# A change to a kernel

A Trainium2 kernel in raw Bass. Each change is traced through the code before it is run; then its result is given, and at the end why.

## The reference

~~~python
import numpy as np
import jax
import jax.numpy as jnp
def _softmax(x, axis=-1):
    return jax.nn.softmax(x, axis=axis)
def _gelu(x):
    return jax.nn.gelu(x, approximate=True)
def _silu(x):
    return jax.nn.silu(x)
def _sigmoid(x):
    return jax.nn.sigmoid(x)
def _layernorm(x, axis=-1, eps=1e-05):
    m = jnp.mean(x, axis=axis, keepdims=True)
    v = jnp.var(x, axis=axis, keepdims=True)
    return (x - m) / jnp.sqrt(v + eps)
def _scatter_add(tgt, idx, src, axis=0):
    return tgt.at[idx].add(src)
def _segment_sum(src, seg, n):
    return jax.ops.segment_sum(src, seg, n)
kernel_name = 'mk_macaron_d1_jaxref_r8_7b8864'
def setup_inputs(seed: int=0):
    np.random.seed(seed)
    _w = jnp.asarray
    def _L0_attn_setup():
        import jax, jax.numpy as jnp
        import numpy as np
        B, S, E, H, G = (2, 256, 256, 16, 4)
        D = E // H
        key = jax.random.key(seed)
        ks = jax.random.split(key, 7)
        scale = 1.0 / np.sqrt(E)
        x = jax.random.normal(ks[0], (B, S, E), dtype=jnp.float32)
        Wq = jax.random.normal(ks[1], (H, E, D), dtype=jnp.float32) * scale
        bq = jax.random.normal(ks[2], (H, D), dtype=jnp.float32) * 0.02
        Wk = jax.random.normal(ks[3], (G, E, D), dtype=jnp.float32) * scale
        bk = jax.random.normal(ks[4], (G, D), dtype=jnp.float32) * 0.02
        Wv = jax.random.normal(ks[5], (G, E, D), dtype=jnp.float32) * scale
        bv = jax.random.normal(ks[6], (G, D), dtype=jnp.float32) * 0.02
        return {'x': x, 'Wq': Wq, 'bq': bq, 'Wk': Wk, 'bk': bk, 'Wv': Wv, 'bv': bv}
    _L0_attn_in = _L0_attn_setup()
    def _L0_ffn_setup():
        import jax, jax.numpy as jnp
        import numpy as np
        H, I, E = (256, 512, 8)
        B, S = (2, 256)
        key = jax.random.key(seed)
        ks = jax.random.split(key, 5)
        scale = 0.02
        return {'hidden_states': jax.random.normal(ks[0], (B, S, H), dtype=jnp.float32), 'router_w': jax.random.normal(ks[1], (H, E), dtype=jnp.float32) * scale, 'gate_w': jax.random.normal(ks[2], (E, H, I), dtype=jnp.float32) * scale, 'up_w': jax.random.normal(ks[3], (E, H, I), dtype=jnp.float32) * scale, 'down_w': jax.random.normal(ks[4], (E, I, H), dtype=jnp.float32) * scale}
    _L0_ffn_in = _L0_ffn_setup()
    _d = {'L0_attn_x': _L0_attn_in['x'], 'L0_attn_Wq': _L0_attn_in['Wq'], 'L0_attn_bq': _L0_attn_in['bq'], 'L0_attn_Wk': _L0_attn_in['Wk'], 'L0_attn_bk': _L0_attn_in['bk'], 'L0_attn_Wv': _L0_attn_in['Wv'], 'L0_attn_bv': _L0_attn_in['bv'], 'L0_ffn_router_w': _L0_ffn_in['router_w'], 'L0_ffn_gate_w': _L0_ffn_in['gate_w'], 'L0_ffn_up_w': _L0_ffn_in['up_w'], 'L0_ffn_down_w': _L0_ffn_in['down_w']}
    _x0 = _d['L0_attn_x']
    _d['L0_attn_x'] = jax.random.normal(jax.random.fold_in(jax.random.key(seed), 1), (8, 256, 256), dtype=_x0.dtype)
    del _x0
    return _d
def reference(L0_attn_x, L0_attn_Wq, L0_attn_bq, L0_attn_Wk, L0_attn_bk, L0_attn_Wv, L0_attn_bv, L0_ffn_router_w, L0_ffn_gate_w, L0_ffn_up_w, L0_ffn_down_w):
    def _L0_attn_ref(x, Wq, bq, Wk, bk, Wv, bv):
        import jax, jax.numpy as jnp
        import numpy as np
        B, S, E, H, G = (2, 256, 256, 16, 4)
        D = E // H
        h, e, d = Wq.shape
        g = Wk.shape[0]
        per = h // g
        s = x.shape[1]
        q = jnp.einsum('bse,hed->bhsd', x, Wq) + bq[None, :, None, :]
        kg = jnp.einsum('bse,ged->bgsd', x, Wk) + bk[None, :, None, :]
        vg = jnp.einsum('bse,ged->bgsd', x, Wv) + bv[None, :, None, :]
        k = jnp.repeat(kg, per, axis=1)
        v = jnp.repeat(vg, per, axis=1)
        scores = jnp.einsum('bhqd,bhkd->bhqk', q, k) * (1.0 / np.sqrt(d))
        causal = jnp.triu(jnp.ones((s, s), dtype=bool), k=1)
        scores = jnp.where(causal[None, None, :, :], -jnp.inf, scores)
        attn = jax.nn.softmax(scores, axis=-1)
        out = jnp.einsum('bhqk,bhkd->bhqd', attn, v)
        return out.transpose(0, 2, 1, 3).reshape(x.shape[0], s, h * d)
    def _L0_ffn_ref(hidden_states, router_w, gate_w, up_w, down_w):
        import jax, jax.numpy as jnp
        import numpy as np
        H, I, E = (256, 512, 8)
        B, S = (2, 256)
        hidden_shape = hidden_states.shape
        x = hidden_states.reshape(-1, hidden_shape[-1])
        route = jax.nn.sigmoid(x @ router_w)
        max_ind = jnp.argmax(route, axis=1)
        max_prob = jnp.take_along_axis(route, max_ind[:, None], axis=1)
        out = jnp.zeros_like(x)
        num_experts = gate_w.shape[0]
        for e in range(num_experts):
            mask = (max_ind == e)[:, None]
            h = jax.nn.silu(x @ gate_w[e]) * (x @ up_w[e])
            out = out + jnp.where(mask, h @ down_w[e], 0.0)
        out = out * max_prob
        return out.reshape(hidden_shape)
    x = L0_attn_x
    x = x + 0.5 * _L0_ffn_ref(_layernorm(x, axis=-1), L0_ffn_router_w, L0_ffn_gate_w, L0_ffn_up_w, L0_ffn_down_w)
    x = x + _L0_attn_ref(_layernorm(x, axis=-1), L0_attn_Wq, L0_attn_bq, L0_attn_Wk, L0_attn_bk, L0_attn_Wv, L0_attn_bv)
    x = x + 0.5 * _L0_ffn_ref(_layernorm(x, axis=-1), L0_ffn_router_w, L0_ffn_gate_w, L0_ffn_up_w, L0_ffn_down_w)
    return x
_drawn_inputs = setup_inputs
def setup_inputs(seed=0):
    import zlib
    import numpy as np
    out = dict(_drawn_inputs(seed))
    spreads = {}
    factors = {'L0_attn_bq': 8.0,
     'L0_attn_bk': 8.0,
     'L0_ffn_router_w': 4.376,
     'L0_ffn_gate_w': 4.08,
     'L0_ffn_up_w': 4.045,
     'L0_ffn_down_w': 4.043}
    for name, (base, spread) in spreads.items():
        noise = np.random.default_rng([zlib.crc32(name.encode()), seed]).standard_normal(out[name].shape)
        drawn = base * np.exp(spread * noise) if base else spread * noise
        out[name] = jnp.asarray(drawn.astype(out[name].dtype))
    for name, factor in factors.items():
        out[name] = (out[name] * factor).astype(out[name].dtype)
    return out
~~~

## The kernel

This version passes the check below. Parts that the changes do not touch are left out, as marked.

~~~python
from contextlib import ExitStack
import concourse.bass as bass
import numpy as np
from concourse import mybir
F32 = mybir.dt.float32
BF16 = mybir.dt.bfloat16
I32 = mybir.dt.int32
ALU = mybir.AluOpType
ACT = mybir.ActivationFunctionType
AX = mybir.AxisListType
P = 128
B, S, H = 8, 256, 256
T = B * S
NT = T // P
C = H // P
TB = S // P
NE, I = 8, 512
IC = I // P
BA = 5
TA = TB * BA
# ... lines 21 to 26 left out
NS = 2 * NE + NO
WE = 3 * C * I
NH, NG, D = 16, 4, 16
HG = NH // NG
PAD = 2 * T
EPS = 1e-5
RSQRT_MAGIC = float(0x5F3759DF)
NEG = -1e30
Q_PART = (0, 0, 0, 2, 1, 1)
K_PART = (2, 1, 0, 0, 0, 1)
# ... lines 37 to 42 stand in the diff
FIRST_B = (5, 6)
STAGE = 8
SIDE = (0, 2)
FINAL = B - 1
NQV = 4
LATE = NH // 4 * B - 7
CONST = {"ident": P, "desc": NE, "lower": NE * NE, "srow": NSB, "base": NE, "end": NE, "over": NE, "prow": 1}
CONST_AT = dict(zip(CONST, np.cumsum([0] + list(CONST.values())[:-1]).tolist()))
# ... lines 51 to 57 left out
def tile_of(p):
    return p if p < MIX or p >= NP else 2 * NE if p == MIX else p - 1
# ... lines 60 to 63 left out
def constants():
# ... lines 65 to 70 left out
    put(f, CONST_AT, "ident", np.eye(P))
# ... lines 72 to 88 left out
def macaron(nc, x, wq, bq, wkv, bk, bv, router, wall, constf, constb, onerow,
            out):
    with ExitStack() as ctx:
        def sb(name, shape, dt=F32):
            return ctx.enter_context(nc.sbuf_tensor(name, shape, dt))
        def sem(name):
            return ctx.enter_context(nc.semaphore(name))
        def dram(name, shape, dt=F32):
            return nc.dram_tensor(name, shape, dt).ap()
        rows = dram("rows", (T, H))
        x2d = dram("x2d", (T, H))
        ffn_out = [x2d, out]
        W = sb("W", [P, NE * WE])
        xnrT = sb("xnrT", [P, C, S])
        wr = sb("wr", [P, C, NE])
        wrc = sb("wrc", [P, C, NE])
        wq_s = sb("wq_s", [P, C, NH * D])
        wkv_s = sb("wkv_s", [P, C, 2 * NG * D])
# ... lines 107 to 147 left out
        JV = sb("JV", [P, 2 * 3 * S], BF16)
# ... lines 149 to 153 left out
        ms = sb("ms", [P, 3, NS])
        half = QB * NH * S // 2
        full = QB * (NH + NG) * S // 2
        shapes = (("xt", (NT, H)), ("q32", (2, S)), ("qr", (2, S)), ("qp", (2, 3, S)), ("xn", (2, TB, H)),
                  ("xnT", (2, C, S)), ("PT", (2, 3 * 512)))
# ... lines 159 to 166 left out
        xt, q32, qr, xn, xnT, PT = (views[name] for name in ("xt", "q32", "qr", "xn", "xnT", "PT"))
        PTf = PT.rearrange("p a b -> p (a b)")
# ... lines 169 to 180 left out
        xT, used = part(0, 2, C, P)
        xs, used = part(used, 2, H)
# ... lines 183 to 185 left out
        xg, used = part((QB - 1) * NH * S // 2, XG, H)
        k32 = sb("k32", [NG * D, S])
        kr = sb("kr", [NG * D, S])
        vT = sb("vT", [P, S])
        kp = JV[0:NG * D, 0:2 * 3 * S].rearrange("p (r k s) -> p r k s", r=2, k=3)
        Qs = area[:, 0:half].bitcast(BF16).rearrange("p (r h s) -> p r h s", r=QB, h=NH)
        Ks = area[:, half:full].bitcast(BF16).rearrange("p (r h s) -> p r h s", r=QB, h=NG)
        V = sb("V", [P, VB, TB, NG, 2 * D])
        mxa = sb("mxa", [P, 2, TB, NH])
        nmx = sb("nmx", [P, TB, NH], BF16)
# ... lines 196 to 202 stand in the diff
        at = sb("at", [P, TB, HG * D])
        bank = [ctx.enter_context(nc.psum_tensor(f"bank{i}", [P, 512], F32)) for i in range(8)]
        bankm = bank[6][:, 0:P].bitcast(BF16)
        def cst(name):
            return cf[:, CONST_AT[name]:CONST_AT[name] + CONST[name]]
        def cstb(name):
            return cb[:, CONSTB_AT[name]:CONSTB_AT[name] + CONSTB[name]]
        ident, identb = cst("ident"), cstb("identb")
# ... lines 211 to 220 left out
        s_const = sem("s_const")
        s_one = sem("s_one")
        dve = sem("dve")
        pool = sem("pool")
        s_st = [sem(f"s_st{k}") for k in range(3)]
        s_rs = [sem(f"s_rs{k}") for k in range(3)]
        s_xn = sem("s_xn")
        s_xp = [sem(f"s_xp{k}") for k in range(3)]
# ... lines 229 to 236 stand in the diff
        s_lp = [sem(f"s_lp{l}") for l in range(2)]
        s_ex = [sem(f"s_ex{l}") for l in range(2)]
        s_oh = [sem(f"s_oh{l}") for l in range(2)]
        s_ra = [sem(f"s_ra{l}") for l in range(2)]
        s_ja = [sem(f"s_ja{l}") for l in range(2)]
        s_sa = [sem(f"s_sa{l}") for l in range(2)]
        s_ia = [sem(f"s_ia{l}") for l in range(2)]
# ... lines 244 to 249 left out
        f_g = [[sem(f"f_g{l}_{i}") for i in range(XG)] for l in range(2)]
        f_xl = [sem(f"f_xl{l}") for l in range(2)]
        f_s = [[sem(f"f_s{l}_{i}") for i in range(OB)] for l in range(2)]
        f_xp = [sem(f"f_xp{l}") for l in range(2)]
# ... lines 254 to 290 left out
        LN_GROUPS = (((0, BA), (BA, B)), ((0, 1), (1, 4), (4, 5)))
        def tiles(k, i):
            b0, b1 = LN_GROUPS[k][i]
            return TB * b0, TB * b1
        def ln_sums(k, t, seen):
            if t % TB == 0:
                nc.vector.wait_ge(s_x[t // TB], 16 * (k + 1))
            nc.vector.bn_stats(bn[:, t, :], xt[:, t, :]).then_inc(dve, 1)
            seen[0] += 1
        def ln_stats(k, i, seen):
            t0, t1 = tiles(k, i)
            nc.vector.wait_ge(dve, seen[0])
            for t in range(t0, t1):
                nc.vector.bn_aggr(mv[:, t, :], bn[:, t, :]).then_inc(dve, 1)
            seen[0] += t1 - t0
            nc.vector.wait_ge(dve, seen[0])
            link(nc.vector.tensor_scalar(ve[:, t0:t1], mv[:, t0:t1, 1], EPS, None, ALU.add), seen)
            link(nc.vector.tensor_scalar(hv[:, t0:t1], ve[:, t0:t1].bitcast(I32), 1, None,
                                         ALU.arith_shift_right), seen)
            nc.vector.tensor_scalar(rs[:, t0:t1], hv[:, t0:t1], -1.0, RSQRT_MAGIC,
                                    ALU.mult, ALU.add).then_inc(s_st[k], 1)
# ... lines 312 to 322 left out
        def newton(v, r, n, done, seen, steps=range(3)):
            for step in steps:
                plink(nc.gpsimd.tensor_tensor(n, r, r, ALU.mult), seen)
                plink(nc.gpsimd.tensor_tensor(n, n, v, ALU.mult), seen)
                plink(nc.gpsimd.tensor_scalar(n, n, -0.5, 1.5, ALU.mult, ALU.add), seen)
                last = nc.gpsimd.tensor_tensor(r, r, n, ALU.mult)
# ... lines 329 to 332 left out
        def newton_dve(v, r, n, done, seen, beside=()):
            others = iter(beside)
# ... lines 335 to 342 left out
            for step in range(3):
                then(nc.vector.scalar_tensor_tensor(out=n, in0=r, scalar=-0.5, in1=r,
                                                    op0=ALU.mult, op1=ALU.mult))
                then(nc.vector.tensor_tensor(n, n, v, ALU.mult))
                last = nc.vector.scalar_tensor_tensor(out=r, in0=n, scalar=1.5, in1=r,
                                                      op0=ALU.add, op1=ALU.mult)
                if step < 2:
                    then(last)
            last.then_inc(done, 1)
        def ln_newton(k, i, seen, eng=nc.gpsimd):
            t0, t1 = tiles(k, i)
            v, r, n = ve[:, t0:t1], rsf[:, t0:t1], nw[:, t0:t1]
            eng.wait_ge(s_st[k], i + 1)
# ... lines 356 to 362 stand in the diff
            lo, hi = max(b - 1, 0), b + 5
            if b == FINAL:
                return a[:, B - 2:B]
            if b == 0:
                return a[:, hi:hi + 1]
            return a[:, lo:hi + 1:hi - lo] if hi < B else a[:, lo:lo + 1]
        def round_tiles(b):
# ... lines 370 to 392 left out
        def round_guess(b, seen):
            nc.vector.wait_ge(dve, seen[0])
            nc.vector.tensor_scalar(of_round(rs[:], b), of_round(hv[:], b), -1.0, RSQRT_MAGIC,
                                    ALU.mult, ALU.add).then_inc(s_st[2], 1)
# ... lines 397 to 409 left out
        def ln_apply(b, eng=nc.vector, which=range(TB)):
# ... lines 411 to 415 left out
            for i in which:
                t = TB * b + i
                eng.tensor_scalar(xn[:, b % 2, i, :], xt[:, t, :], mv[:, t, 0:1], rsf[:, t:t + 1],
                                  ALU.subtract, ALU.mult).then_inc(s_xn, 1)
        def ln_transpose(k, b, ps):
# ... lines 421 to 427 left out
            o = ps[:].rearrange("p (c s) -> p c s", c=C)
            for i in range(TB):
                for c in range(C):
                    last = nc.tensor.transpose(o[:, c, i * P:(i + 1) * P],
                                               src[:, i, c * P:(c + 1) * P], ident)
            last.then_inc(s_xp[k], 1)
        def ln_evacuate(k, b, ps):
            nc.scalar.wait_ge(s_xp[k], b + 1)
            dst = xnT[:, b % 2] if k < 2 else xnrT[:]
            nc.scalar.copy(dst, ps[:].rearrange("p (c s) -> p c s", c=C)).then_inc(s_xs[k], 1)
        def centre_pe():
            pe = nc.tensor
            pe.wait_ge(s_wr, 16)
            pe.wait_ge(s_avg, 1)
            for c in range(C):
                last = pe.matmul(bank[5][:, 0:NE], avg, wr[:, c, :], start=(c == 0), stop=(c == C - 1))
            last.then_inc(s_wc, 1)
        def centre_dve():
            v = nc.vector
# ... lines 447 to 473 stand in the diff
            for i in range(TB):
                for c in range(C):
                    last = pe.matmul(ps[:, i * NE:(i + 1) * NE], xnrT[:, c, i * P:(i + 1) * P],
                                     wrc[:, c, :], start=(c == 0), stop=(c == C - 1))
            last.then_inc(s_lp[1], 1)
        def logits_copy(b, ps):
            a = nc.scalar
            a.wait_ge(s_lp[1], b + 1)
            a.copy(lg[:, TB * b:TB * b + TB], ps[:, 0:TB * NE].rearrange("p (t e) -> p t e", e=NE)).then_inc(s_ls, 1)
        def route_scale(l, phase):
            v = nc.vector
            t0, t1 = PHASE_TILES[phase]
# ... lines 486 to 492 stand in the diff
                raw = lg[:, t0:t1]
            v.tensor_tensor(sg[:, t0:t1], raw, rsf[:, t0:t1].unsqueeze(2).to_broadcast([P, t1 - t0, NE]),
                            ALU.mult).then_inc(s_sg[l], 1)
        def route_exp(l, phase):
            a = nc.scalar
            t0, t1 = PHASE_TILES[phase]
            a.wait_ge(s_sg[l], phase + 1)
            a.activation(sg[:, t0:t1], sg[:, t0:t1], ACT.Exp, scale=-1.0).then_inc(s_ex[l], 1)
        def rows_written(eng, phase):
            if phase == 0:
                eng.wait_ge(s_rowa, 16 * BA)
            else:
                eng.wait_ge(s_rowb, 16 * (B - BA))
        def write_rows(eng, b):
            eng.wait_ge(a_x3, NG * (b + 1))
            eng.dma_start(rows[S * b:S * b + S, :].rearrange("(t p) f -> p t f", p=P),
                          xt[:, TB * b:TB * b + TB, :]).then_inc(s_rowa if b < BA else s_rowb, 16)
        def route_choice(l, phase, seen, parts=(0, 1, 2)):
            v = nc.vector
            t0, t1 = PHASE_TILES[phase]
            n = t1 - t0
            sgt, eqt, pmt, payt, prt, valst = (a[:, t0:t1] for a in (sg, eq, pm, pay, pr, vals))
            mxt = payt[:, :, 0]
            desc = cst("desc").unsqueeze(1).to_broadcast([P, n, NE])
            if 0 in parts:
                mark(v.tensor_copy(payt[:, :, 1], mv[:, t0:t1, 0]), seen)
                mark(v.tensor_copy(payt[:, :, 2], rsf[:, t0:t1]), seen)
                v.wait_ge(s_ex[l], phase + 1)
# ... lines 521 to 523 left out
            if 1 in parts:
                link(v.tensor_tensor(eqt, sgt, mxt.unsqueeze(2).to_broadcast([P, n, NE]), ALU.is_equal), seen)
                link(v.tensor_tensor(eqt, eqt, desc, ALU.mult), seen)
                link(v.tensor_reduce(pmt, eqt, AX.X, ALU.max), seen)
                v.tensor_tensor(oh[:, t0:t1], desc, pmt.unsqueeze(2).to_broadcast([P, n, NE]),
                                ALU.is_equal).then_inc(s_oh[l], 1)
            if 2 in parts:
                mark(v.tensor_copy(valst[:, :, 0:2], cstb("toks").rearrange("p (t k) -> p t k", k=2)[:, t0:t1]), seen)
                link(v.tensor_copy(valst[:, :, 2:5], payt), seen)
                link(v.tensor_tensor(prt, payt, valst[:, :, 2:5], ALU.subtract), seen)
                link(v.tensor_copy(valst[:, :, 5:8], prt), seen)
                mark(v.tensor_tensor(valst[:, :, 8:11], prt, valst[:, :, 5:8], ALU.subtract), seen)
        def first_values(l, seen):
# ... lines 537 to 539 left out
            v.tensor_tensor(V1, oh[:, 0:TA].unsqueeze(2).to_broadcast([P, TA, NV, NE]),
                            vals[:, 0:TA].unsqueeze(3).to_broadcast([P, TA, NV, NE]), ALU.mult).then_inc(s_ja[l], 1)
        def first_ranks(l, seen, ranks):
            v = nc.vector
            v.wait_ge(s_ra[l], 1)
            link(v.tensor_tensor(rg[:, 0:TA], ranks[:, 0:TA * NE].rearrange("p (t e) -> p t e", e=NE),
                                 oh[:, 0:TA], ALU.mult), seen)
# ... lines 547 to 553 left out
        def slots(l, phase, seen, ps):
            v = nc.vector
            j0, n = ((0, NE), (NE, NSB))[phase]
            done = (s_ia, s_ib)[phase][l]
            v.wait_ge((s_sa, s_sb)[phase][l], 1)
            link(v.tensor_copy(sl[:, :, 0:n], ps[:, 0:NV * n].rearrange("p (k j) -> p k j", k=NV)), seen)
            link(v.scalar_tensor_tensor(out=tf[:, 0:n], in0=sl[:, 0, 0:n], scalar=float(PAD), in1=sl[:, 1, 0:n],
                                        op0=ALU.add, op1=ALU.add), seen)
            v.tensor_scalar(gidx[:, j0:j0 + n], tf[:, 0:n], float((TA * P, T)[phase] - 1), None,
                            ALU.min).then_inc(done, 1)
            v.tensor_copy(sidx[:, j0:j0 + n], tf[:, 0:n]).then_inc(done, 1)
            msj = ms[:, :, j0:j0 + n]
            link(v.tensor_tensor(msj, sl[:, 2:5, 0:n], sl[:, 5:8, 0:n], ALU.add), seen)
            link(v.tensor_tensor(msj, msj, sl[:, 8:11, 0:n], ALU.add), seen)
            if phase == 0:
                mark(v.tensor_copy(na[:, 0, :], ps[:, NV * NE:NV * NE + NE]), seen)
            link(v.tensor_scalar(msj[:, 0], msj[:, 0], 0.5, None, ALU.mult), seen)
        def rest_places(l, seen, ranks):
# ... lines 572 to 578 left out
            link(v.tensor_tensor(rem[:, 0, :], na[:, 1, :], bt[:, 3, :], ALU.subtract), seen)
            mark(v.tensor_tensor(bt[:, 2, :], cst("base"), bt[:, 3, :], ALU.subtract), seen)
# ... lines 581 to 583 left out
            link(v.tensor_tensor(lw[:], no[:].unsqueeze(1).to_broadcast([P, NE, NE]), lower, ALU.mult), seen)
            link(v.tensor_reduce(bt[:, 0, :], lw[:], AX.X, ALU.add), seen)
            link(v.tensor_tensor(bt[:, 1, :], bt[:, 0, :], no[:], ALU.add), seen)
            mark(v.scalar_tensor_tensor(out=bt[:, 3, :], in0=bt[:, 0, :], scalar=float(SUB), in1=cst("over"),
                                        op0=ALU.mult, op1=ALU.add), seen)
            mark(v.tensor_scalar(bt[:, 4, :], bt[:, 0, :], float(NQ), None, ALU.min), seen)
            link(v.tensor_scalar(bt[:, 5, :], bt[:, 1, :], float(NQ), None, ALU.min), seen)
            link(v.tensor_tensor(bt[:, 5, :], bt[:, 5, :], bt[:, 4, :], ALU.subtract), seen)
            link(v.scalar_tensor_tensor(out=rem[:, 1, :], in0=bt[:, 5, :], scalar=-float(SUB), in1=rem[:, 0, :],
                                        op0=ALU.mult, op1=ALU.add), seen)
            link(v.tensor_scalar(tl[:], rem[:, 1, :], float(P), -1.0, ALU.max, ALU.add), seen)
            link(v.tensor_scalar(tl[:], tl[:], P.bit_length() - 1, None, ALU.arith_shift_right), seen)
            mark(v.scalar_tensor_tensor(out=bt[:, 6, :], in0=bt[:, 5, :], scalar=float(SUB), in1=cst("end"),
                                        op0=ALU.mult, op1=ALU.add), seen)
            mark(v.tensor_tensor(bt[:, 7, :], bt[:, 5, :], bt[:, 0, :], ALU.add), seen)
            link(v.tensor_tensor(lw[:], tl[:].unsqueeze(1).to_broadcast([P, NE, NE]), lower, ALU.mult), seen)
            mark(v.tensor_scalar(bt[:, 7, :], bt[:, 7, :], -float(SUB), float(P), ALU.mult, ALU.add), seen)
            link(v.tensor_reduce(bt[:, 8, :], lw[:], AX.X, ALU.add), seen)
            mark(v.tensor_tensor(bt[:, 4, :], bt[:, 8, :], tl[:], ALU.add), seen)
            link(v.scalar_tensor_tensor(out=bt[:, 7, :], in0=bt[:, 8, :], scalar=float(P), in1=bt[:, 7, :],
                                        op0=ALU.mult, op1=ALU.add), seen)
        def rest_positions(l, seen):
# ... lines 606 to 611 left out
            link(v.tensor_tensor(rg[:], rg[:], by_expert(bt[:, 3, :]), ALU.mult), seen)
            link(v.tensor_tensor(rg[:], rg[:], rk[:], ALU.add), seen)
            link(v.tensor_tensor(sg[:], sg[:], by_expert(bt[:, 7, :]), ALU.mult), seen)
            link(v.tensor_tensor(rg[:], rg[:], sg[:], ALU.add), seen)
            link(v.tensor_tensor(rg[:], rg[:], oh[:], ALU.mult), seen)
            mark(v.tensor_scalar(gone[:], pa[:], float(P), -float(P * NS), ALU.is_lt, ALU.mult), seen)
# ... lines 618 to 634 left out
        def rest_values(l, quarters):
# ... lines 636 to 638 left out
            for t in (h * i for i in quarters):
                v.tensor_tensor(J1[:, t:t + h], J[:, t:t + h].unsqueeze(2).to_broadcast([P, h, NV, NSB]),
                                vals[:, t:t + h].unsqueeze(3).to_broadcast([P, h, NV, NSB]),
                                ALU.mult).then_inc(s_jb[l], 1)
        def rest_experts(l, seen):
# ... lines 644 to 647 left out
            link(v.tensor_scalar(ef4[:, 1, :], ef4[:, 0, :], float(NE - 1), float(P), ALU.min, ALU.mult), seen)
# ... lines 649 to 653 left out
            link(v.tensor_scalar(ef[:, 1, :], ef[:, 0, :], float(NE - 1), float(WE), ALU.min, ALU.mult), seen)
            v.tensor_copy(eoff[:, 0:n], ef[:, 1, :]).then_inc(s_us[l], 1)
            v.tensor_copy(eoff[:, n:n + 1], bt[0:1, 4, NE - 1:NE]).then_inc(s_us[l], 1)
        def warm(n=WARM, ps=bank[3]):
            for i in range(n):
                nc.tensor.matmul(ps[:], identb, cstb("mask"), start=True, stop=True)
# ... lines 660 to 670 left out
        def first_counts_pe(ps):
            for t in range(TA):
                nc.tensor.matmul(ps[:, NV * NE:NV * NE + NE], cstb("ones"), oh[:, t, :],
                                 start=(t == 0), stop=(t == TA - 1))
        def first_slots_pe(l, ps):
            pe = nc.tensor
            for t in range(TA):
# ... lines 678 to 681 left out
                last = pe.matmul(ps[:, 0:NV * NE], R1[:, t, :], V1[:, t].rearrange("p k e -> p (k e)"),
# ... lines 683 to 697 left out
        def rest_slots_pe(l, ps):
            pe = nc.tensor
            for t in range(NT):
                if t % (NT // NQV) == 0:
                    pe.wait_ge(s_jb[l], 3 + t // (NT // NQV))
                last = pe.matmul(ps[:, 0:NV * NSB], R1[:, t, :], J1[:, t].rearrange("p k j -> p (k j)"),
# ... lines 704 to 711 left out
        def gather(l, j):
# ... lines 713 to 715 left out
            gather_from(table, xg[:, j % XG, :], tile_of(j), f_g[l][j % XG])
        def scatter(l, j):
            t = tile_of(j)
            nc.gpsimd.indirect_dma_start(
                ffn_out[l], bass.IndirectOffsetOnAxis(ap=sidx[:, bass.ds(t, 1)], axis=0),
                ob[:, j % OB, :], None, bounds_check=T - 1, oob_is_err=False).then_inc(f_s[l][j % OB], 16)
# ... lines 722 to 724 left out
        def scattered(l, n):
# ... lines 726 to 728 left out
            if n < 2 * NE + NO:
                p.wait_ge(f_g[l][n % XG], 16 * (n // XG + 1))
# ... lines 731 to 743 left out
        def ffn_pool(l, seen):
# ... lines 745 to 748 left out
            for j in range(XG):
                gather(l, j)
            for j in range(1, NP):
                p.wait_ge(f_o[l], j)
                scatter(l, j - 1)
                if j == FIRST_B[l]:
# ... lines 755 to 757 left out
                    for n in range(NE, FIRST_B[l] + XG - 1):
                        gather(l, n)
                if FIRST_B[l] <= j and j + XG - 1 <= NP:
                    gather(l, j + XG - 1)
# ... lines 762 to 770 left out
        def ffn_transpose(l, n):
            pe = nc.tensor
            pe.wait_ge(f_xl[l], n + 1)
            if n >= 1:
                pe.wait_ge(f_xs[l], n)
            for c in range(C):
                last = pe.transpose(bank[5][:, c * P:(c + 1) * P],
                                    xs[:, n % 2, c * P:(c + 1) * P], ident)
            last.then_inc(f_xp[l], 1)
        def ffn_transpose_hidden(l, n):
# ... lines 781 to 785 left out
            for i in range(IC):
                last = pe.transpose(bank[4][:, i * P:(i + 1) * P], hh[:, n % 2, i * P:(i + 1) * P], ident)
            last.then_inc(f_hp[l], 1)
        def ffn_gate_up(l, j, off):
# ... lines 790 to 794 left out
            for m, done in ((0, f_gp), (1, f_up)):
                ps = bank[2 * m + j % 2]
                for c in range(C):
                    w = (m * C + c) * I
                    if j == MIX:
                        for q in range(NQ):
                            last = pe.matmul(ps[SUB * q:SUB * q + SUB, :], xT[:, j % 2, c, SUB * q:SUB * q + SUB],
                                             stage[:, q, w:w + I], start=(c == 0), stop=(c == C - 1),
                                             tile_position=(0, SUB * q))
                    elif mixed(j):
                        last = pe.matmul(ps[:], xT[:, j % 2, c, :], W[:, bass.ds(off + w, I)],
                                         start=(c == 0), stop=(c == C - 1))
                if not mixed(j):
                    for i in range(IC):
                        for c in range(C):
                            w = off + (m * C + c) * I + i * P
                            last = pe.matmul(ps[:, i * P:(i + 1) * P], W[:, w:w + P], xT[:, j % 2, c, :],
                                             start=(c == 0), stop=(c == C - 1))
                last.then_inc(done[l], 1)
        def ffn_down(l, n, off):
# ... lines 815 to 821 left out
            for i in range(IC):
                at = 2 * C * I + i * H
# ... lines 824 to 848 left out
                if mixed(j - 1):
                    ffn_transpose_hidden(l, j - 1)
                ffn_down(l, j - 1, off)
        def ffn_pe(l):
            pe = nc.tensor
            offs = [(tile_of(j) % NE) * WE for j in range(NP)]
            for j in range(NP):
                if j == 0:
                    ffn_transpose(l, 0)
                    if l == 0:
                        warm(3)
                    else:
                        ln_transpose(2, B - 1, bank[4])
                if l == 0 and j < NE:
                    pe.wait_ge(s_w[j], 48)
                    pe.nop().then_inc(s_pace, 1)
                if j == MIX:
                    pe.wait_ge(s_sw, 16 * NQ * (l + 1))
                if j == MIX + 1:
                    ffn_transpose_hidden(l, MIX)
                ffn_gate_up(l, j, offs[j])
# ... lines 870 to 882 left out
        def ffn_act(l):
            a = nc.scalar
            def copy_tile(n):
                a.wait_ge(f_xp[l], n + 1)
                if n >= 2:
                    a.wait_ge(f_up[l], n - 1)
                a.copy(xT[:, n % 2], bank[5][:, 0:H].rearrange("p (c s) -> p c s", c=C)).then_inc(f_xs[l], 1)
            def copy_hidden(n):
                a.wait_ge(f_hp[l], mixed_before(n) + 1)
                a.wait_ge(f_y[l], n - 1)
                a.copy(hT[:, n % 2], bank[4][:].rearrange("p (i s) -> p i s", i=IC)).then_inc(f_hs[l], 1)
# ... lines 894 to 911 left out
            for j in range(NP):
                if j == 0:
                    copy_tile(0)
                    if l == 1:
                        ln_evacuate(2, B - 1, bank[4])
                if j == MIX + 1:
                    copy_hidden(MIX)
                gate(j)
                if j + 1 < NP:
                    copy_tile(j + 1)
                if l == 1 and j == 0:
                    logits_copy(B - 1, bank[7])
# ... lines 924 to 938 stand in the diff
                    v.wait_ge(f_s[l][n % OB], 16 * (n // OB))
                t = tile_of(n)
                v.scalar_tensor_tensor(out=ob[:, n % OB, :], in0=bank[6][:, 0:H],
                                       scalar=ms[:, 0, t:t + 1], in1=xg[:, n % XG, :],
                                       op0=ALU.mult, op1=ALU.add).then_inc(f_o[l], 1)
            def hidden(n):
                v.wait_ge(f_si[l], n + 1)
# ... lines 946 to 950 left out
                else:
                    if mixed_before(n) >= 2:
                        v.wait_ge(f_hp[l], mixed_before(n) - 1)
                    out = hh[:, n % 2, :]
                v.tensor_tensor(out, sil[:, n % 2, :], bank[2 + n % 2][:], ALU.mult).then_inc(f_h[l], 1)
            def further(n, used):
                if n == 2 * NE + NO:
# ... lines 958 to 964 stand in the diff
                with v.Else():
# ... lines 966 to 983 stand in the diff
                    rest_places(l, seen, bank[7])
                if j == SIDE[l] + 1:
                    rest_positions(l, seen)
                if j == SIDE[l] + 2:
                    rest_onehots(l)
                    rest_values(l, (0,))
                if j == SIDE[l] + 3:
# ... lines 991 to 998 left out
        def a_proj_q(b, ps=bank[7], halves=(0, 1)):
# ... lines 1000 to 1002 left out
            for m in halves:
                for c in range(C):
                    last = pe.matmul(ps[:, m * S:(m + 1) * S], wq_s[:, c, m * P:(m + 1) * P],
                                     xnT[:, b % 2, c, :], start=(c == 0), stop=(c == C - 1))
            if 1 in halves:
                last.then_inc(a_q, 1)
        def a_proj_kv(b, ps=bank[6]):
            for c in range(C):
                last = nc.tensor.matmul(ps[:, 0:S], wkv_s[:, c, :], xnT[:, b % 2, c, :],
                                        start=(c == 0), stop=(c == C - 1))
            last.then_inc(a_kv, 1)
        def a_vt_act(b, ps=bank[6]):
# ... lines 1015 to 1018 left out
            a.copy(vT[NG * D:P], ps[NG * D:P, 0:S]).then_inc(a_vt, 1)
        def a_vt_pe(b, ps=bank[6]):
            nc.tensor.wait_ge(a_vt, b + 1)
            nc.tensor.wait_ge(a_k32, b + 1)
            for i in range(TB):
                last = nc.tensor.transpose(ps[:, S + i * NG * D:S + (i + 1) * NG * D],
                                           vT[NG * D:P, i * P:(i + 1) * P], ident[NG * D:P, NG * D:P])
            last.then_inc(a_vp, 1)
        def a_split_act(b, ps=bank[7]):
# ... lines 1028 to 1031 left out
            for m in range(2):
                last = a.activation(q32[:, m, :], ps[:, m * S:(m + 1) * S], ACT.Identity,
                                    bias=bq_s[:, m:m + 1])
            last.then_inc(a_q32, 1)
        def a_split_act2(b):
# ... lines 1037 to 1040 left out
            a.copy(qp[:, b % 2, 0], q32[:]).then_inc(a_qh, 1)
            a.wait_ge(a_k32, b + 1)
            a.copy(kp[:, b % 2, 0], k32[:]).then_inc(a_qh, 1)
        def a_split_act3(b):
            a = nc.scalar
            a.wait_ge(a_qr, 2 * b + 1)
            a.copy(qp[:, b % 2, 1], qr[:]).then_inc(a_qm, 1)
            a.wait_ge(a_qr, 2 * b + 2)
            a.copy(kp[:, b % 2, 1], kr[:]).then_inc(a_qm, 1)
        def a_split_dve(b, ps=bank[6]):
            a_split_k(b, ps)
            a_split_v(b, ps)
        def a_split_k(b, ps=bank[6]):
# ... lines 1054 to 1057 left out
            v.tensor_scalar(k32[:], ps[0:NG * D, 0:S], bk_s[:], None, ALU.add).then_inc(a_k32, 1)
        def a_split_v(b, ps=bank[6]):
            v = nc.vector
            v.wait_ge(a_vp, b + 1)
            v.tensor_tensor(V[:, b % VB, :, :, 0:D],
                            ps[:, S:S + TB * NG * D].rearrange("p (t g d) -> p t g d", t=TB, g=NG),
                            bv_s[:].rearrange("p (g d) -> p g d", g=NG).unsqueeze(1).to_broadcast([P, TB, NG, D]),
                            ALU.add).then_inc(a_v, 1)
        def a_split_dve2(b, v=nc.vector):
# ... lines 1067 to 1069 left out
            v.tensor_tensor(qr[:], q32[:], qp[:, b % 2, 0], ALU.subtract).then_inc(a_qr, 1)
            v.wait_ge(a_qh, 2 * b + 2)
            v.tensor_tensor(kr[:], k32[:], kp[:, b % 2, 0], ALU.subtract).then_inc(a_qr, 1)
        def a_split_dve3(b, v=nc.vector):
            v.wait_ge(a_qm, 2 * b + 1)
            v.tensor_tensor(qp[:, b % 2, 2], qr[:], qp[:, b % 2, 1], ALU.subtract).then_inc(a_ql, 1)
            v.wait_ge(a_qm, 2 * b + 2)
            v.tensor_tensor(kp[:, b % 2, 2], kr[:], kp[:, b % 2, 1], ALU.subtract).then_inc(a_ql, 1)
# ... lines 1078 to 1098 left out
        def a_max_pe(m, u):
# ... lines 1100 to 1113 left out
            else:
                for h in range(2):
                    pe.matmul(o[:, h * S:(h + 1) * S], Qs[0:KROWS, r, HG * g + 2 * (u - 1) + h, P:S],
                              Ks[0:KROWS, r, g, :], start=(h == 0), stop=False)
                last = pe.matmul(o[:].rearrange("p (h k) -> p h k", h=2)[:, :, P:S], identb,
# ... lines 1119 to 1134 left out
        def a_neg_dve(b):
# ... lines 1136 to 1139 left out
            v.tensor_scalar(nmx[:], mxa[:, b % 2], -1.0, None, ALU.mult).then_inc(a_nm, 1)
# ... lines 1141 to 1146 left out
        def a_neg_copy(b):
# ... lines 1148 to 1151 left out
            v.tensor_copy(mT[:], bankm[0:NH, 0:S]).then_inc(a_ms, 1)
        def a_scores(n, u):
# ... lines 1154 to 1164 left out
            else:
                rhs = Qs[0:KROWS + 1, r, HG * g:HG * g + HG, P:S]
# ... lines 1167 to 1183 left out
        def a_values(n):
# ... lines 1185 to 1190 left out
            c0 = (n % 2) * S
            for h in range(HG):
                pe.matmul(bank[5][32 * h:32 * h + 32, c0:c0 + S], V[:, b % VB, 0, g, :],
                          PT[:, n % 2, h * S:(h + 1) * S], start=True, stop=False, tile_position=(0, 32 * h))
            for h in range(HG):
                last = pe.matmul(bank[5][32 * h:32 * h + 32, c0 + P:c0 + S], V[:, b % VB, 1, g, :],
# ... lines 1197 to 1199 left out
        def a_values_copy(n):
# ... lines 1201 to 1204 left out
            a.copy(OT[:, n % 2, :], bank[5][:, (n % 2) * S:(n % 2) * S + S]).then_inc(a_os, 1)
        def heads_bank(n):
            return bank[3] if n >= LATE and n % 2 else bank[7]
        def a_heads_pe(n):
# ... lines 1209 to 1216 left out
            for i in range(TB):
                last = pe.transpose(heads_bank(n)[:, i * P:(i + 1) * P], OT[:, n % 2, i * P:(i + 1) * P], ident)
            last.then_inc(a_ot, 1)
        def heads(n):
            return heads_bank(n)[:, 0:S].rearrange("p (t h d) -> p t h d", t=TB, h=HG)
# ... lines 1222 to 1224 left out
        def a_heads_div(n, seen):
            nc.vector.wait_ge(dve, seen[0])
            mark(nc.vector.tensor_tensor(at[:].rearrange("p t (h d) -> p t h d", h=HG), heads(n)[:, :, :, 0:D],
                                         rc[:].unsqueeze(3).to_broadcast([P, TB, HG, D]), ALU.mult), seen)
        def a_heads_add(n, seen):
            b, g = divmod(n, NG)
            nc.vector.wait_ge(dve, seen[0])
            xs = xt[:, TB * b:TB * b + TB, HG * D * g:HG * D * (g + 1)]
            nc.vector.tensor_tensor(xs, xs, at[:], ALU.add).then_inc(a_x3, 1)
# ... lines 1234 to 1237 left out
        def _(sp):
            for b in range(B):
                sp.dma_start(xt[:, TB * b:TB * b + TB, :],
                             x[S * b:S * b + S, :].rearrange("(t p) f -> p t f", p=P)).then_inc(s_x[b], 16)
# ... lines 1242 to 1256 left out
            for b in range(B):
                sp.dma_start(xt[:, TB * b:TB * b + TB, :],
                             x2d[S * b:S * b + S, :].rearrange("(t p) f -> p t f", p=P)).then_inc(s_x[b], 16)
# ... lines 1260 to 1267 left out
                    a_max_row(sp, b + 1)
                if b + 3 < B:
                    a_stack(sp, b + 3)
        @block.gpsimd
        def _(p):
            seen = [0]
            nc.gpsimd.memset(V[:], 0.0).then_inc(s_const, 1)
# ... lines 1275 to 1281 stand in the diff
            a_split_dve2(1, p)
            a_split_dve3(1, p)
            a_split_dve2(2, p)
            a_split_dve3(2, p)
            ln_newton(1, 2, seen)
            a_mask(0)
            for n in range(NG * B):
# ... lines 1289 to 1299 left out
                if n == LATE - 1:
                    round_newton(B - 3, seen, (2,))
                if LATE + 2 <= n < LATE + 5:
                    round_newton(B - 2, seen, (n - LATE - 2,))
            ffn_pool(1, seen)
        @block.scalar
        def _(a):
# ... lines 1307 to 1324 stand in the diff
                ln_evacuate(1, b, PRO_T[b])
                a_split_act(b, PRO_Q[b])
                a_vt_act(b, PRO_KV[b])
                a_split_act2(b)
                a_split_act3(b)
            ln_evacuate(1, 3, PRO_T[3])
            for u in range(3):
                a_exp(0, u)
            for n in range(NG * B):
# ... lines 1334 to 1345 left out
                if g == 2 and b >= 1:
                    ln_evacuate(2, b - 1, bank[6])
# ... lines 1348 to 1354 left out
                if n == LATE:
                    route_exp(1, 0)
                if g == 3 and b + 4 < B:
                    ln_evacuate(1, b + 4, bank[6])
# ... lines 1359 to 1361 left out
        def _(v):
            seen = [0]
            v.memset(R1[:, 0:4, :], 0.0).then_inc(s_zero, 1)
            v.memset(avg, 1.0 / H).then_inc(s_avg, 1)
            for t in range(*tiles(0, 0)):
                ln_sums(0, t, seen)
                if t == 1:
                    centre_dve()
# ... lines 1370 to 1381 stand in the diff
            for t in range(*tiles(1, 0)):
                ln_sums(1, t, seen)
            ln_stats(1, 0, seen)
            ln_newton(1, 0, seen, v)
            ln_apply(0)
            ln_stats(1, 1, seen)
            v.wait_ge(s_const, 2)
            for t in range(*tiles(1, 2)):
                ln_sums(1, t, seen)
# ... lines 1391 to 1394 left out
            ln_stats(1, 2, seen)
# ... lines 1396 to 1456 left out
                if n == LATE + 5:
                    slots(1, 0, seen, bank[4][:, P:])
            for n in (NG * B - 2, NG * B - 1):
                a_heads_sum(n, seen)
                a_heads_div(n, seen)
                a_heads_add(n, seen)
            ffn_dve(1, seen)
# ... lines 1464 to 1489 stand in the diff
            pe.wait_ge(s_st[1], 1)
            warm()
            ln_transpose(1, 0, PRO_T[0])
            a_proj_q(0, PRO_Q[0])
            a_proj_kv(0, PRO_KV[0])
            ln_transpose(1, 1, PRO_T[1])
            a_vt_pe(0, PRO_KV[0])
# ... lines 1497 to 1500 left out
            for m in range(NG + 3):
                for u in range(3):
                    a_max_pe(m, u)
                    if 2 <= m <= NG + 1:
                        warm(1, bank[0])
# ... lines 1506 to 1527 left out
            for n in range(NG * B):
# ... lines 1529 to 1563 left out
                if g == 0 and b == B - 3:
                    pe.wait_ge(s_ls, b - 1)
                    warm(5, bank[6])
# ... lines 1567 to 1581 left out
def kernel(**inputs):
# ... lines 1583 to 1589 left out
    arrays = {
        "x": a["L0_attn_x"].reshape(T, H),
        "wq": np.ascontiguousarray(wq),
        "bq": np.ascontiguousarray(bq.T),
        "wkv": np.concatenate([a["L0_attn_Wk"].transpose(1, 2, 0).reshape(H, -1),
                               a["L0_attn_Wv"].transpose(1, 0, 2).reshape(H, -1)], 1),
        "bk": np.ascontiguousarray(a["L0_attn_bk"].T).reshape(NG * D, 1),
# ... lines 1597 to 1601 left out
        "onerow": np.ones((1, QB * NG * S), ml_dtypes.bfloat16),
# ... lines 1603 to 1606 left out
    out = nc.dram_tensor("out", (T, H), F32, kind="ExternalOutput").ap()
    macaron(nc, *args, out)
    r = run_bass_kernel_spmd(nc, [arrays], core_ids=[0])
    return r.results[0]["out"].reshape(B, S, H)
~~~

## The check

Each version is built for the chip and then run in the instruction-level simulator with its race detector on. The run must end, and the outputs must be finite and agree with the reference within bounds. A version can fail by a data race, a semaphore race, a deadlock, NaN or inf, wrong values, a read of memory that it has not written, or a refusal by the build. The simulator fills memory that was never written with NaN and refuses most reads of bytes that still belong to an earlier tile.

## Change 1, to the kernel above

~~~diff
--- before.py
+++ after.py
@@ -37,6 +37,8 @@
 KROWS = len(Q_PART) * D
 EARLY = 3
 WARM = 10
+WARM_FRONT = 7
+WARM_WAIT = 12
 PHASE_TILES = ((0, TA), (TA, NT))
 NV = 11
 XG, OB, QB, VB = NE, 4, 3, 4
@@ -196,7 +198,6 @@
         mT = sb("mT", [NH, S], BF16)
         fin = sb("fin", [1, 2])
         hh = PTf[:, 4 * I:6 * I].rearrange("p (r i) -> p r i", r=2)
-        lgT = PTf[0:NE, 0:T]
         J1 = PTf[:, 0:NT * NV * NSB // 2].bitcast(BF16).rearrange("p (t k j) -> p t k j", t=NT, k=NV)
         OT = sb("OT", [P, 2, S])
         rc = sb("rc", [P, TB, HG])
@@ -229,8 +230,6 @@
         s_xs = [sem(f"s_xs{k}") for k in range(3)]
         s_rowa = sem("s_rowa")
         s_rowb = sem("s_rowb")
-        s_lr = sem("s_lr")
-        s_lt = sem("s_lt")
         s_ls = sem("s_ls")
         s_sg = [sem(f"s_sg{l}") for l in range(2)]
         s_pace = sem("s_pace")
@@ -356,7 +355,7 @@
             if eng is nc.gpsimd:
                 newton(v, r, n, s_rs[k], seen)
                 return
-            beside = [lambda t=t: ln_sums(k, t, seen) for t in range(*tiles(k, i + 1))]
+            beside = [lambda t=t: ln_sums(k, t, seen) for t in range(*tiles(k, i + 1))] if k == 1 and i == 0 else ()
             newton_dve(v, r, n, s_rs[k], seen, beside)
         def of_round(a, b):
             a = a.rearrange("p (b t) -> p b t", t=TB)
@@ -447,27 +446,18 @@
             v.wait_ge(s_wc, 1)
             v.tensor_tensor(wrc[:], wr[:], bank[5][:, 0:NE].unsqueeze(1).to_broadcast([P, C, NE]),
                             ALU.subtract).then_inc(s_wc, 1)
-        def logits_rows(b):
+        def logits_first(b):
             pe = nc.tensor
             pe.wait_ge(s_xs[0], b + 1)
             if b == 0:
                 pe.wait_ge(s_wc, 2)
-            if b >= 2:
-                pe.wait_ge(s_lt, b - 1)
-            for c in range(C):
-                last = pe.matmul(bank[2 + b % 2][0:NE, 0:S], wrc[:, c, :], xnT[:, b % 2, c, :],
-                                 start=(c == 0), stop=(c == C - 1))
-            last.then_inc(s_lr, 1)
-        def logits_rows_copy(b):
-            nc.scalar.wait_ge(s_lr, b + 1)
-            nc.scalar.copy(lgT[:, S * b:S * b + S], bank[2 + b % 2][0:NE, 0:S]).then_inc(s_lt, 1)
-        def logits_turn(phase):
-            pe = nc.tensor
-            t0, t1 = PHASE_TILES[phase]
-            pe.wait_ge(s_lt, t1 // TB)
-            for t in range(t0, t1):
-                last = pe.transpose(bank[4][:, t * NE:(t + 1) * NE], lgT[:, t * P:(t + 1) * P], ident[0:NE, 0:NE])
-            last.then_inc(s_lp[0], t1 // TB - t0 // TB)
+            ps = bank[4 if b < BA else 3]
+            for i in range(TB):
+                t = TB * b + i
+                for c in range(C):
+                    last = pe.matmul(ps[:, t * NE:(t + 1) * NE], xnT[:, b % 2, c, i * P:(i + 1) * P],
+                                     wrc[:, c, :], start=(c == 0), stop=(c == C - 1))
+            last.then_inc(s_lp[0], 1)
         def logits(b, ps):
             pe = nc.tensor
             pe.wait_ge(s_xs[2], b + 1)
@@ -486,7 +476,7 @@
             if l == 0:
                 v.wait_ge(s_lp[0], t1 // TB)
                 v.wait_ge(s_rs[0], phase + 1)
-                raw = bank[4][:, t0 * NE:t1 * NE].rearrange("p (t e) -> p t e", e=NE)
+                raw = bank[(4, 3)[phase]][:, t0 * NE:t1 * NE].rearrange("p (t e) -> p t e", e=NE)
             else:
                 v.wait_ge(s_ls, t1 // TB)
                 v.wait_ge(s_rs[2], (t1 // TB + 1, FINAL + 1)[phase])
@@ -924,15 +914,16 @@
                 if l == 1 and j == 1:
                     route_exp(1, 1)
             further(NP, tiles_over(a, l))
+        def normalise(l, n):
+            v = nc.vector
+            v.wait_ge(f_g[l][n % XG], 16 * (n // XG + 1))
+            if n >= 2:
+                v.wait_ge(f_xp[l], n - 1)
+            t = tile_of(n)
+            v.tensor_scalar(xs[:, n % 2, :], xg[:, n % XG, :], ms[:, 1, t:t + 1], ms[:, 2, t:t + 1],
+                            ALU.subtract, ALU.mult).then_inc(f_xl[l], 1)
         def ffn_dve(l, seen):
             v = nc.vector
-            def normalise(n):
-                v.wait_ge(f_g[l][n % XG], 16 * (n // XG + 1))
-                if n >= 2:
-                    v.wait_ge(f_xp[l], n - 1)
-                t = tile_of(n)
-                v.tensor_scalar(xs[:, n % 2, :], xg[:, n % XG, :], ms[:, 1, t:t + 1], ms[:, 2, t:t + 1],
-                                ALU.subtract, ALU.mult).then_inc(f_xl[l], 1)
             def finish(n):
                 v.wait_ge(f_y[l], n + 1)
                 if n >= OB:
@@ -958,7 +949,7 @@
                     finish(n - 1)
                     return
                 with v.If(used > n - NP):
-                    normalise(n)
+                    normalise(l, n)
                     hidden(n)
                     finish(n - 1)
                     further(n + 1, used)
@@ -966,18 +957,17 @@
                     finish(n - 1)
             ahead = SIDE[l] + 4
             for j in range(NP):
-                if j == 0:
-                    normalise(0)
-                    normalise(1)
                 if l == 1 and j == 0:
+                    normalise(l, 0)
+                    normalise(l, 1)
                     round_last(seen)
                 if l == 1 and j == 1:
                     route_scale(1, 1)
                 if ahead < j < NP - 1:
-                    normalise(j + 1)
+                    normalise(l, j + 1)
                 hidden(j)
                 if j < ahead:
-                    normalise(j + 2)
+                    normalise(l, j + 2)
                 if l == 1 and j == 1:
                     route_choice(1, 1, seen)
                 if j == SIDE[l]:
@@ -1275,7 +1265,6 @@
             p.wait_ge(s_const, 1)
             nc.gpsimd.memset(V[:, :, :, :, D:D + 1], 1.0).then_inc(s_const, 1)
             p.wait_ge(s_const, 2)
-            ln_newton(0, 1, seen)
             ffn_pool(0, seen)
             ln_newton(1, 1, seen)
             ln_apply(2, p)
@@ -1307,18 +1296,12 @@
             a.dma_start(cf[:], constf).then_inc(s_cf, 16)
             a.dma_start(wr[:], router.rearrange("(c p) e -> p c e", p=P)).then_inc(s_wr, 16)
             a.dma_start(cb[:], constb).then_inc(s_cb, 16)
-            for b in range(BA + 1):
+            for b in range(B):
                 if b >= 2:
-                    a.wait_ge(s_lr, b - 1)
+                    a.wait_ge(s_lp[0], b - 1)
                 ln_evacuate(0, b, bank[6 + b % 2])
-                if b >= 1:
-                    logits_rows_copy(b - 1)
-            route_exp(0, 0)
-            for b in range(BA + 1, B):
-                a.wait_ge(s_lr, b - 1)
-                ln_evacuate(0, b, bank[6 + b % 2])
-                logits_rows_copy(b - 1)
-            logits_rows_copy(B - 1)
+                if b == BA:
+                    route_exp(0, 0)
             route_exp(0, 1)
             ffn_act(0)
             for b in range(3):
@@ -1370,12 +1353,20 @@
             ln_stats(0, 0, seen)
             ln_newton(0, 0, seen, v)
             route_scale(0, 0)
-            ln_stats(0, 1, seen)
+            t0, t1 = tiles(0, 1)
+            ln_sums(0, t0, seen)
             v.wait_ge(s_cb, 16)
             route_choice(0, 0, seen)
             first_values(0, seen)
             first_ranks(0, seen, bank[5])
+            ln_sums(0, t0 + 1, seen)
             slots(0, 0, seen, bank[1])
+            for t in range(t0 + 2, t1):
+                ln_sums(0, t, seen)
+            ln_stats(0, 1, seen)
+            normalise(0, 0)
+            ln_newton(0, 1, seen, v)
+            normalise(0, 1)
             route_scale(0, 1)
             route_choice(0, 1, seen)
             ffn_dve(0, seen)
@@ -1464,26 +1455,24 @@
         @block.tensor
         def _(pe):
             pe.wait_ge(s_zero, 1)
-            for i in range(WARM):
+            for i in range(WARM_FRONT):
                 pe.matmul(bank[3][:], R1[:, 0, :], R1[:, 0:4, :].rearrange("p t r -> p (t r)"), start=True, stop=True)
-            centre_pe()
             pe.wait_ge(s_cf, 16)
             for b in range(B):
                 if b >= 2:
                     pe.wait_ge(s_xs[0], b - 1)
                 ln_transpose(0, b, bank[6 + b % 2])
-                if b >= 1:
-                    logits_rows(b - 1)
-                if b == BA:
-                    logits_turn(0)
+                if b == 0:
+                    centre_pe()
+                else:
+                    logits_first(b - 1)
                 if b == BA + 1:
                     pe.wait_ge(s_cb, 16)
                     first_ranks_pe(0, bank[5], bank[1])
                 if b == B - 1:
                     first_slots_pe(0, bank[1])
-            logits_rows(B - 1)
-            logits_turn(1)
-            warm(4, bank[2])
+            logits_first(B - 1)
+            warm(WARM_WAIT, bank[2])
             ffn_pe(0)
             pe.wait_ge(s_aw, 16 * 5)
             pe.wait_ge(s_fin[0], 1)
~~~

### Trace

1. Hunks in order.
- Constants: `WARM_FRONT = 7` and `WARM_WAIT = 12` are added.
- The `lgT` view of `PTf` goes, and so do semaphores `s_lr` and `s_lt`.
- `ln_newton`: `beside` is non-empty only for k=1, i=0.
- `logits_rows`, `logits_rows_copy` and `logits_turn` go; `logits_first(b)` writes logits straight into bank 4 (b < 5) or bank 3 (b >= 5) and increments `s_lp[0]` by 1.
- `route_scale` with l=0 reads bank 4 in phase 0 and bank 3 in phase 1.
- `normalise(l, n)` is lifted out of `ffn_dve`; for l=0, tiles 0 and 1 are no longer normalised inside it.
- gpsimd: `ln_newton(0, 1, seen)` is removed.
- scalar: a single loop over b, with `route_exp(0, 0)` at b=5.
- vector: prologue reordered; `normalise(0, 0)`, `ln_newton(0, 1, seen, v)` and `normalise(0, 1)` come before `route_scale(0, 1)`.
- tensor: 7 front warm matmuls, `centre_pe` after the first transpose, `logits_first`, then `warm(WARM_WAIT, bank[2])`.

2. Shape and accumulation in `logits_first`. `xnT[:, b % 2, c, i*P:(i+1)*P]` is [128, 128] stationary, and `wrc[:, c, :]` is [128, 8] moving. The output is 8 columns at t*8. For b=0, t=0,1 gives columns 0..15; for b=4, t=8,9 gives 64..79 of bank 4; for b=7, t=14,15 gives 112..127 of bank 3. Does the next group's start damage an earlier group? By the Trainium skill's PSUM page a first matmul clears bits over the bank, not data. Each pair c=0, c=1 is finished before the next start, so earlier sums stay. Closed.

3. Is `s_lp[0]` counted right? Eight calls, +1 each, all by PE. `route_scale(0, 0)` waits t1//TB = 5 and `route_scale(0, 1)` waits 8. The scalar engine waits `s_lp[0] >= b - 1` before overwriting `xnT[:, b % 2]`: at b=2 it needs 1, so `logits_first(0)` has read slot 0; at b=7 it needs 6, so `logits_first(5)` has read slot 1. Closed by those waits.

4. Can the prologue lock up? PE at b=0 transposes, then `centre_pe` needs `s_wr` and `s_avg`; the memset for `s_avg` precedes every DVE sum. `centre_dve` runs after t=1 and raises `s_wc`, which `logits_first(0)` waits on at 2. Scalar at b=5 evacuates batch 5 first, then `route_exp(0, 0)` waits `s_sg[0] >= 1`; that needs `s_lp[0] >= 5`, given by `logits_first(4)` in PE's trip b=5, which needs only `s_xs[0] >= 5`. No cycle is visible there.

5. `ln_newton(0, 0, seen, v)` now has no sums beside it, so are batches 5..7 still summed? tiles(0, 1) is (10, 16): t=10 before `route_choice(0, 0)`, t=11 before `slots`, and 12..15 after, then `ln_stats(0, 1)`. All six are there. `ln_newton(0, 1)` takes the `()` branch, so `LN_GROUPS[0][2]` is never indexed. `s_rs[0]` still reaches 2, now from DVE, and `route_scale(0, 1)` waits for 2.

6. Bank 4 against bank 3 in mid-prologue. While DVE reads bank 4 in `route_scale(0, 0)`, PE writes bank 3 from `logits_first(5)` onward, so the split avoids that collision. The seven front matmuls into bank 3 precede on the same engine, and matmuls finish in program order. `warm(WARM_WAIT, bank[2])` is in bank 2. Closed as far as the prologue.

7. What touches bank 3 after `logits_first(7)` and before `route_scale(0, 1)` has read it? `ffn_pe(0)` at j=0 runs `ffn_transpose(l, 0)` and then, for l=0, `warm(3)`. The default is `def warm(n=WARM, ps=bank[3])`, and each trip is `nc.tensor.matmul(ps[:], identb, cstb("mask"), start=True, stop=True)`: all 512 columns of bank 3 are overwritten. The reader takes columns t0*NE:t1*NE = 80..127 of that bank.

8. Does a wait order them? Before `warm(3)` PE has only `pe.wait_ge(f_xl[l], n + 1)` in `ffn_transpose`, thus `f_xl[0] >= 1`. That is raised by `normalise(0, 0)`. On DVE the sequence is `normalise(0, 0)`, `ln_newton(0, 1, seen, v)` (three Newton rounds), `normalise(0, 1)`, `route_scale(0, 1)`. The releasing increment comes before the read of bank 3, not after it. `warm` takes no wait in its printed body, and no wait on `s_sg[0]` stands between the transpose and `warm(3)`.

9. Was that ordering supplied in the old code? There phase-1 logits lay in bank 4 and `normalise(0)` sat inside `ffn_dve`, after `route_scale(0, 1)`. Both protections are gone: the data moved to bank 3 and the release moved earlier. After the release PE has two transposes before it overwrites the bank, while DVE has a chain of dependent Newton operations and a `normalise` first. So the overwrite not only may precede the read but very likely does; the logits of tiles 10..15 would become warm-up products. The PSUM page also says a TensorE write and a VectorE read of one bank and quadrant at once raise a collision.

10. Remaining places. Bank 5: `first_ranks` reads it on DVE before `normalise(0, 0)`, so the transpose into bank 5 is ordered by `f_xl`. Bank 1: `slots` reads it earlier on DVE too. `normalise(0, 0)` reads `ms[:, 1:3, 0]`, written by `slots` through `link`, whose body is left out. `xg` slots are guarded by `f_g`. `ffn_gate_up(0, 1)` writes bank 3 as well, with its opening waits left out, but `warm(3)` comes first anyway.

11. Weighing: counts, shapes and prologue progress hold. The one fault is the unordered pair `warm(3)` on bank 3 against the read in `route_scale(0, 1)`. It is unordered on every schedule, so a race detector would report it; wrong routing would be the later consequence. The forecast is a data race on PSUM bank 3.

Verdict before the run: it fails with a data race (chance of passing: 4 in 100).

### Result

The version produced NaN or inf.

~~~text
NonfiniteError: dt.float32@sg_set+80:[[128, 128], [1, 48]]_acted has 4968 nonfinite elements, 80.859375%
~~~

## Trying a fix

Steps 7 to 9 found this fault. `sg_set+80`, 48 columns wide, is the `route_exp(0, 1)` output for tiles 10 to 15. Nonfinite where column exceeds row in bank 3's columns 80..127: 80+...+127 = 4968, fitting a causal `mask` of `NEG` written by `warm(3)`.

~~~diff
--- before.py
+++ after.py
@@ -847,5 +847,5 @@
                     ffn_transpose(l, 0)
                     if l == 0:
-                        warm(3)
+                        warm(3, bank[2])
                     else:
                         ln_transpose(2, B - 1, bank[4])
~~~

Bank 2 holds nothing live: `warm(WARM_WAIT, bank[2])` fills it just before, and `ffn_gate_up(0, 0)` restarts it on the same engine. Its later bank 3 write follows `f_xs[0]`, which ACT raises after `route_exp(0, 1)` has waited for the logits read. No count or space changes. The remaining risk is a hidden second fault around the earlier `normalise(0, 0)`, whose buffers in `area` are partly left out. Chance of passing: 88 in 100.

The patched version passed the check.

The run confirms that moving `warm(3)` off bank 3 is enough for the check; the patched version was not run on a chip. The patch cures the fault and gives up nothing: the three warm matmuls and the early `normalise(0, 0)` stay, and no wait is added. That `ffn_gate_up` at j = 1 comes after `ffn_transpose(0, 1)` and its wait on `f_xs[0]` rests on left-out lines of `ffn_pe`.

## Why change 1 failed

Rule (from the code): bank 3 must keep the phase-1 logits until `route_scale(0, 1)` has read them. Any writer of that bank, `warm` with its default `ps=bank[3]` included, has to come before the logits or after that read. Before the change the logits lay in bank 4, and the release of PE came after the read in DVE's own order.

A chip would be harmed too (not run): nothing orders the pair, and the Trainium skill's PSUM page calls a simultaneous access a collision.

The trace in hindsight. The place was right: steps 7 to 9 reach the overwrite and the early release. Step 11 went wrong in the kind: "a race detector would report it; wrong routing would be the later consequence". It took the detector to speak first and never evaluated the warm products. The printed code gave the lead: `warm` multiplies an identity by `cstb("mask")`, `NEG = -1e30` is printed, and `route_exp` applies `ACT.Exp, scale=-1.0`, so a large negative logit becomes inf once `route_scale` has passed it on. The mask's body is not printed, but step 9 wrote "warm-up products" and did not ask their size. Why the detector did not report the pair first is not shown by the message. The patched version's pass agrees with step 10, which named no second fault.

To carry over. When a change moves live data to another PSUM bank or raises a release earlier, check every writer of that bank against the read, one that reaches the bank through a default argument, such as a warm-up matmul, included. Then carry the overwriting values through the next function to name the symptom.
